# A change to a kernel

A Trainium2 kernel in raw Bass. Each change is traced through the code before it is run; then its result is given, and at the end why.

## The inputs

From the reference program:

~~~python
kernel_name = 'mk_sandwich_d1_jaxref_r8_02bf34'
~~~

The reference program's inputs, by name, type and shape:

~~~text
L0_attn_x: float32 [16, 256, 128]
L0_attn_W_in: float32 [128, 512]
L0_attn_b_in: float32 [512]
L0_attn_conv_w: float32 [256, 1, 4]
L0_attn_conv_b: float32 [256]
L0_attn_W_xp: float32 [256, 32]
L0_attn_b_xp: float32 [32]
L0_attn_W_dt: float32 [256, 256]
L0_attn_b_dt: float32 [256]
L0_attn_A_log: float32 [256, 16]
L0_attn_D_skip: float32 [256]
L0_attn_W_out: float32 [256, 128]
L0_attn_b_out: float32 [128]
L0_attn_alpha: float32 [128]
L0_attn_beta: float32 [128]
L0_ffn_weight: float32 [128, 128]
L0_ffn_bias: float32 [128]
~~~

## The kernel

This version passes the check below. Parts that the changes do not touch are left out, as marked.

~~~python
from contextlib import ExitStack
import concourse.bass as bass
from concourse import mybir
F32 = mybir.dt.float32
BF16 = mybir.dt.bfloat16
I32 = mybir.dt.int32
ALU = mybir.AluOpType
ACT = mybir.ActivationFunctionType
AX_X = mybir.AxisListType.X
ABSMAX = bass.bass_isa.ReduceOp.absmax
P = 128
DM = 128
DI = 256
HALVES = DI // P
DS = 16
TAPS = 4
L = 256
BATCH = 16
PAIR = 2
PAIRS = BATCH // PAIR
TC = L // P
CH = PAIR * TC
TOK = PAIR * L
# ... lines 24 to 30 stand in the diff
STD_EPS = 1e-6
FP8_MAX = 448.0
EXP_BITS = 0x7F800000
FP8_LEAST = 2.0 ** -6
ROUND_AT = 1.5 * 2.0 ** 20
class Pair:
    def __init__(self, value, least=None):
        self.v = value
        self.least = value if least is None else least
    def plus(self, k):
        return Pair(self.v + k, self.least + k)
    def after(self, d):
        if isinstance(self.v, int):
            return self.v >= d
        assert self.least >= d
        return True
def nth(pair, per, k):
    return pair.v * per + k
def trailing(pair, par, n, lag):
    if n >= lag:
        return pair, par, n - lag
    if not pair.after(1):
        return None
    return pair.plus(-1), 1 - par, n - lag + UNITS
def build_sandwich(nc, x, W_in, b_in, conv_w, conv_b, W_xp, b_xp, W_dt, b_dt, A_log, D_skip,
                   W_out, b_out, alpha, beta, ffn_w, ffn_b, out):
    ctx = ExitStack()
    with ctx:
        def sb(name, shape, dt=F32):
            return ctx.enter_context(nc.sbuf_tensor(name, shape, dt))
        def ps(name, shape):
# ... lines 62 to 68 stand in the diff
        w_xp = sb("w_xp", [P, HALVES, 2 * DS])
        w_out = sb("w_out", [P, HALVES, DM])
        w_ffn = sb("w_ffn", [P, DM])
        w_ffnT = sb("w_ffnT", [P, DM])
        bin_c = sb("bin_c", [P, 2 * HALVES])
        cw = sb("cw", [P, HALVES, TAPS])
        cb = sb("cb", [P, HALVES])
        bdt = sb("bdt", [P, HALVES])
        dskip = sb("dskip", [P, HALVES])
        a_log = sb("a_log", [P, HALVES, DS])
        a_exp = sb("a_exp", [P, HALVES, DS])
        a_neg = sb("a_neg", [P, HALVES, DS])
        bxp_r = sb("bxp_r", [P, 2 * DS])
        bout_r = sb("bout_r", [P, DM])
        alpha_r = sb("alpha_r", [P, DM])
        beta_r = sb("beta_r", [P, DM])
        fb_r = sb("fb_r", [P, DM])
        ident = sb("ident", [P, P])
        minus_half = sb("minus_half", [P, CH])
        half = sb("half", [P, CH])
        st = sb("st", [P, CH, 6])
# ... lines 90 to 96 stand in the diff
        cv = sb("cv", [P, HALVES, PAIR, L])
        zv = sb("zv", [P, HALVES, TOK])
        xc = sb("xc", [P, 2, HALVES, TOK])
        sz = sb("sz", [P, 2, HALVES, TOK])
        dt_v = sb("dt_v", [P, HALVES, TOK])
        dt_e = sb("dt_e", [P, HALVES, TOK])
        delta = sb("delta", [P, 2, HALVES, PAIR, L])
        u = sb("u", [P, HALVES, TOK])
# ... lines 105 to 113 left out
        yv = sb("yv", [P, HALVES, TOK])
        yg = sb("yg", [P, HALVES, TOK])
        res = sb("res", [P, CH * DM])
        nrm = sb("nrm", [P, CH * DM])
# ... lines 118 to 124 left out
        amax_p = sb("amax_p", [P, PAIRS])
# ... lines 126 to 130 left out
        wqT = sb("wqT", [P, DM], BF16)
        x_amax = sb("x_amax", [P, 1])
        x_scale = sb("x_scale", [P, 4])
        xq = sb("xq", [P, 2, TOK], BF16)
# ... lines 135 to 141 left out
        tq, mq, rq, fo = (state_flat[:, 2 * TOK * k:2 * TOK * (k + 1)].rearrange("p (r n) -> p r n", r=2)
                          for k in range(4))
        ff, fn = (term_flat[:, 2 * TOK * k:2 * TOK * (k + 1)].rearrange("p (r n) -> p r n", r=2)
# ... lines 145 to 147 left out
        fbank = ps("fbank", [P, BANK])
        bbank = ps("bbank", [P, BANK])
        dve_waited = sem("dve_waited")
# ... lines 151 to 157 stand in the diff
        consts_ready = sem("consts_ready")
        a_exp_ready = sem("a_exp_ready")
        a_neg_ready = sem("a_neg_ready")
        ln1_stats = sem("ln1_stats")
        ln1_mv = sem("ln1_mv")
        ln1_var = sem("ln1_var")
        ln1_rstd = sem("ln1_rstd")
# ... lines 165 to 170 stand in the diff
        z_ready = sem("z_ready")
        xc_ready = sem("xc_ready")
        sz_ready = sem("sz_ready")
# ... lines 174 to 180 left out
        uT_ready = sem("uT_ready")
# ... lines 182 to 188 left out
        ysum_ready = sem("ysum_ready")
        back_full = sem("back_full")
# ... lines 191 to 197 left out
        h2T_ready = sem("h2T_ready")
# ... lines 199 to 218 left out
        f_norm = sem("f_norm")
        f_out = sem("f_out")
        stored = [sem("stored_even"), sem("stored_odd")]
# ... lines 222 to 228 stand in the diff
            return t.rearrange("p (j d) -> p j d", d=DM)
        def on_chunks(row):
            return row.unsqueeze(1).to_broadcast([P, CH, row.shape[-1]])
        def column(vector):
            return vector.rearrange("(h p) -> p h", p=P)
        def row(vector):
# ... lines 235 to 258 stand in the diff
                    sp.wait_ge(f_out, nth(grp, 1, 1))
                    sp.dma_start(out_v[:, bass.ds(grp.v * CH, CH), :], chunks(fo[:, par, :])).then_inc(stored[par], 16)
            for par in range(2):
                sp.wait_ge(stored[par], 16 * PAIRS // 2)
        @block.gpsimd
        def _(pool):
# ... lines 265 to 274 stand in the diff
            def front_residual(pr, par):
                pool.wait_ge(xn_ready, nth(pr, 1, 1))
# ... lines 277 to 284 stand in the diff
                if n == 0:
                    pool.wait_ge(bc_ready, nth(pr, 3, 2))
                old = trailing(pr, par, n, DIAGS)
# ... lines 288 to 294 left out
            def add_terms(pr, par, n):
# ... lines 296 to 302 left out
                nc.gpsimd.tensor_tensor(a, a, term[:, n % TERMS, :, :, :], ALU.add).then_inc(sum_done, 1)
            def sum_states(pr, par):
                pool.wait_ge(sum_done, nth(pr, SUMS, SUMS))
                for b in range(PAIR):
                    nc.gpsimd.tensor_tensor(ysumT[:, TC * b:TC * b + TC, :], acc[:, par, b, :, 0, :],
                                            acc[:, par, b, :, 1, :], ALU.add).then_inc(ysum_ready, 1)
            def back_root(pr, k):
                pool.wait_ge(b_var, nth(pr, 3, k + 1))
                nc.gpsimd.tensor_tensor(bstd[:, :], bvar[:, :], (half if k == 0 else minus_half)[:, :], ALU.pow)\
                    .then_inc(b_root, 1)
            def slot(pr, par, front, back, units=UNITS):
                for n in range(units):
                    if units == UNITS:
                        diag_b(pr, par, n)
                    old = trailing(pr, par, n, LAG_A)
                    if old:
# ... lines 319 to 335 stand in the diff
            with pool.Fori(0, (PAIRS - 2) // 2) as i:
                for k in range(2):
                    slot(Pair(i * 2 + (1 + k), 1 + k), 1 - k, True, True)
            slot(Pair(PAIRS - 1), 1, False, True)
            slot(Pair(PAIRS), 0, False, False, LAG_A)
            sum_states(Pair(PAIRS - 1), 1)
            for k in range(3):
                back_root(Pair(PAIRS - 1), k)
            pool.wait_ge(x_local, 1)
            nc.gpsimd.partition_all_reduce(x_amax[:, :], amax_1[:, :], P, ABSMAX).then_inc(x_global, 1)
            def round_up(grp, par):
                pool.wait_ge(t_ready, nth(grp, 1, 1))
                pool.wait_ge(m_step, nth(grp, 2, 2))
                nc.gpsimd.tensor_tensor(rq[:, par, :], tq[:, par, :], mq[:, par, :], ALU.add).then_inc(r_ready, 1)
# ... lines 350 to 352 left out
            def last_sum(grp, par):
                pool.wait_ge(f_norm, nth(grp, 1, 1))
                if grp.after(2):
                    pool.wait_ge(stored[par], (grp.v - par) * 8)
                nc.gpsimd.tensor_tensor(fo[:, par, :], fn[:, par, :], x_all[:, bass.ds(grp.v * TOK, TOK)], ALU.add)\
                    .then_inc(f_out, 1)
            def tail(grp, par, new=True, old=True):
                if new:
                    round_up(grp, par)
                if old:
                    last_root(grp.plus(-1), 1 - par)
                    last_sum(grp.plus(-1), 1 - par)
# ... lines 365 to 367 left out
            with pool.Fori(1, PAIRS // 2 - 1) as i:
                for k in range(2):
                    tail(Pair(i * 2 + (1 + k), 3 + k), 1 - k)
            tail(Pair(PAIRS - 1), 1)
            tail(Pair(PAIRS), 0, new=False)
# ... lines 373 to 382 stand in the diff
                                     ACT.Identity, bias=bin_c[:, h:h + 1]).then_inc(xin_ready, 1)
            def front_silu_x(pr, par):
                act.wait_ge(conv_tap, nth(pr, 2 * TAPS, 2 * TAPS))
                if pr.after(2):
                    act.wait_ge(y_ready, nth(pr.plus(-2), 2, 2))
                nc.scalar.activation(xc[:, par, :, :], cv[:, :, :, :].rearrange("p h b t -> p h (b t)"), ACT.Silu)\
                    .then_inc(xc_ready, 1)
            def front_silu_z(pr, par):
                act.wait_ge(z_ready, nth(pr, 2, 2))
                if pr.after(2):
                    act.wait_ge(gated, nth(pr.plus(-2), 1, 1))
                nc.scalar.activation(sz[:, par, :, :], zv[:, :, :], ACT.Silu).then_inc(sz_ready, 1)
            def front_softplus(pr):
                act.wait_ge(dt_neg, nth(pr, 1, 1))
                nc.scalar.activation(dt_e[:, :, :], dt_e[:, :, :], ACT.Exp).then_inc(sp_exp, 1)
# ... lines 398 to 404 stand in the diff
                if g == 0:
                    act.wait_ge(delta_ready, nth(pr, 1, 1))
# ... lines 407 to 409 left out
                for h in range(HALVES):
                    for s in range(SG):
                        last = nc.scalar.activation(decay[:, g % DECAYS, h, :, s, 1:], delta[:, par, h, :, 1:],
                                                    ACT.Exp, scale=a_neg[:, h, SG * g + s:SG * g + s + 1])
                last.then_inc(decay_ready, 1)
            def scale_c(pr, par, n):
# ... lines 416 to 422 left out
                for c in range(TC):
                    act.wait_ge(hT_ready, nth(pr, 2 * UNITS, 2 * n + c + 1))
                    for s in range(SG):
                        dst = acc[:, par, b, c, s, :] if g == 0 else term[:, n % TERMS, c, s, :]
# ... lines 427 to 435 stand in the diff
                        exp_decay(pr, par, n // PAIR)
# ... lines 437 to 469 stand in the diff
                for k in range(2):
# ... lines 471 to 477 stand in the diff
                nc.scalar.activation(tq[:, par, :], h2T[:, bass.ds(grp.v * TOK, TOK)], ACT.Copy,
                                     scale=x_scale[:, 1:2]).then_inc(t_ready, 1)
            def last_norm(grp, par):
                act.wait_ge(f_shift, nth(grp, 1, 1))
                if grp.after(2):
                    act.wait_ge(f_out, grp.v - 1)
                for j in range(CH):
                    last = nc.scalar.activation(fn[:, par, DM * j:DM * j + DM], ff[:, par, DM * j:DM * j + DM],
                                                ACT.Identity, bias=fshift[:, par, j:j + 1],
                                                scale=frstd[:, par, j:j + 1])
                last.then_inc(f_norm, 1)
            def tail(grp, par, new=True, old=True):
                if new:
                    scale_x(grp, par)
                if old:
                    last_norm(grp.plus(-2), par)
# ... lines 494 to 498 left out
            with act.Fori(2, PAIRS // 2) as i:
                for k in range(2):
                    tail(Pair(i * 2 + k, 4 + k), k)
            tail(Pair(PAIRS), 0, new=False)
# ... lines 503 to 536 stand in the diff
                                                w_xp[:, h, :], start=(h == 0), stop=(h == HALVES - 1))
                last.then_inc(front_full, 1)
# ... lines 539 to 545 stand in the diff
                        last = nc.tensor.transpose(fbank[:, DI * jj + P * h:DI * jj + P * h + P],
                                                   u[:, h, P * j:P * j + P], ident[:, :])
                last.then_inc(front_full, 1)
            def drive_unit(pr, par, n):
                b = n % PAIR
                if n == 0:
                    pe.wait_ge(uT_ready, nth(pr, 2, 2))
                pe.wait_ge(diag_ready, nth(pr, UNITS, n + 1))
                old = trailing(pr, par, n, 2)
                for h in range(HALVES):
# ... lines 556 to 558 left out
                    for c in range(TC):
                        last = nc.tensor.matmul(dst[:, :, P * c:P * c + P], uT[:, par, TC * b + c, P * h:P * h + P],
                                                diag[:, n % DIAGS, c, :, :], start=True, stop=True)
                    last.then_inc(drive_ready, 1)
            def transpose_states(pr, par, n):
                pe.wait_ge(scan_done, nth(pr, 2 * UNITS, 2 * n + 2))
                old = trailing(pr, par, n, 1)
                for c in range(TC):
                    if old:
                        pe.wait_ge(term_ready, nth(old[0], 2 * UNITS, 2 * old[2] + c + 1))
                    for s in range(SG):
                        for h in range(HALVES):
                            last = nc.tensor.transpose(hT[:, c, DI * s + P * h:DI * s + P * h + P],
                                                       state[:, n % STATES, h, s, P * c:P * c + P], ident[:, :])
                    last.then_inc(hT_ready, 1)
            def back_y(pr, h):
                if h == 0:
                    pe.wait_ge(ysum_ready, nth(pr, 2, 2))
                bank_free(back_read, pr, h)
                for j in range(CH):
                    last = nc.tensor.transpose(bbank[:, P * j:P * j + P], ysumT[:, j, P * h:P * h + P], ident[:, :])
                last.then_inc(back_full, 1)
            def back_out(pr):
                pe.wait_ge(gated, nth(pr, 1, 1))
                bank_free(back_read, pr, 2)
                for j in range(CH):
                    for h in range(HALVES):
                        last = nc.tensor.matmul(bbank[:, DM * j:DM * j + DM], yg[:, h, P * j:P * j + P],
                                                w_out[:, h, :], start=(h == 0), stop=(h == HALVES - 1))
                last.then_inc(back_full, 1)
            def back_transpose(pr):
                pe.wait_ge(h2_ready, nth(pr, 1, 1))
                bank_free(back_read, pr, 3)
                for j in range(CH):
                    last = nc.tensor.transpose(bbank[:, P * j:P * j + P], h2[:, DM * j:DM * j + DM], ident[:, :])
                last.then_inc(back_full, 1)
            def slot(pr, par, front, back, units=UNITS):
                for n in range(units):
                    if units == UNITS:
                        drive_unit(pr, par, n)
                    old = trailing(pr, par, n, LAG_T)
                    if old:
# ... lines 601 to 633 stand in the diff
            with pe.Fori(0, (PAIRS - 2) // 2) as i:
                for k in range(2):
                    slot(Pair(i * 2 + (1 + k), 1 + k), 1 - k, True, True)
            slot(Pair(PAIRS - 1), 1, False, True)
            slot(Pair(PAIRS), 0, False, False, LAG_T)
            last_pair = Pair(PAIRS - 1)
            for h in range(HALVES):
                back_y(last_pair, h)
            back_out(last_pair)
            back_transpose(last_pair)
            def tail(grp, par):
                pe.wait_ge(xq_ready, nth(grp, 1, 1))
                if grp.after(2):
                    pe.wait_ge(f_ready, grp.v - 1)
                for j in range(CH):
                    last = nc.tensor.matmul(drive[:, par, 0, DM * j:DM * j + DM], xq[:, par, P * j:P * j + P],
                                            wqT[:, :], start=True, stop=True)
                last.then_inc(f_full, 1)
            tail(Pair(0), 0)
            tail(Pair(1), 1)
            with pe.Fori(1, PAIRS // 2) as i:
                for k in range(2):
                    tail(Pair(i * 2 + k, 2 + k), k)
# ... lines 657 to 666 stand in the diff
                dve.sem_inc(dve_waited, 1)
                for j in range(CH):
# ... lines 669 to 680 stand in the diff
            def front_conv(pr, h):
                dve.wait_ge(xin_ready, nth(pr, 2, h + 1))
                y = cv[:, h, :, :]
                nc.vector.tensor_scalar(y, xin[:, h, :, 0:L], cw[:, h, 0:1], cb[:, h:h + 1], ALU.mult, ALU.add)\
                    .then_inc(conv_tap, 1)
                for k in range(1, TAPS):
                    dve.wait_ge(conv_tap, nth(pr, 2 * TAPS, TAPS * h + k))
# ... lines 688 to 698 stand in the diff
                    dve.wait_ge(dt_ready, nth(pr, 2, 2))
# ... lines 700 to 706 stand in the diff
                    nc.vector.tensor_tensor(Bt[:, par, :, b, :, :].rearrange("p g c s -> p c g s"),
                                            bc[:, b, :, 0:DS].rearrange("p c (g s) -> p c g s", s=SG), bias, ALU.add)\
                        .then_inc(bc_ready, 1)
                nc.vector.tensor_tensor(Ct[:, par, :, :], bc[:, :, :, DS:].rearrange("p b c n -> p (b c) n"),
                                        on_chunks(bxp_r[:, DS:]), ALU.add).then_inc(bc_ready, 1)
            def front_delta(pr, par):
                dve.wait_ge(sp_log, nth(pr, 1, 1))
                d = delta[:, par, :, :, :].rearrange("p h b t -> p h (b t)")
                nc.vector.scalar_tensor_tensor(out=d, in0=dt_v[:, :, :], scalar=0.0, in1=dt_e[:, :, :],
                                               op0=ALU.max, op1=ALU.add).then_inc(delta_ready, 1)
                dve.wait_ge(delta_ready, nth(pr, 1, 1))
                nc.vector.tensor_tensor(u[:, :, :], d, xc[:, par, :, :], ALU.mult).then_inc(u_ready, 1)
            def scan_unit(pr, par, n):
# ... lines 720 to 725 left out
                for h in range(HALVES):
                    dve.wait_ge(drive_ready, nth(pr, 2 * UNITS, 2 * n + h + 1))
                    nc.vector.tensor_tensor_scan(state[:, n % STATES, h, :, :].rearrange("p s t -> p (s t)"),
                                                 decay[:, g % DECAYS, h, b, :, :].rearrange("p s t -> p (s t)"),
                                                 drive[:, n % 2, h, :], 0.0, ALU.mult, ALU.add).then_inc(scan_done, 1)
            def back_y(pr, par, h):
                dve.wait_ge(back_full, nth(pr, 4, h + 1))
                nc.vector.scalar_tensor_tensor(out=yv[:, h, :], in0=xc[:, par, h, :], scalar=dskip[:, h:h + 1],
                                               in1=bbank[:, :], op0=ALU.mult, op1=ALU.add).then_inc(y_ready, 1)
            def back_gate(pr, par):
                dve.wait_ge(y_ready, nth(pr, 2, 2))
                nc.vector.tensor_tensor(yg[:, :, :], yv[:, :, :], sz[:, par, :, :], ALU.mult).then_inc(gated, 1)
            def b_wait(pr, k):
                dve.wait_ge(b_step, nth(pr, B_STEPS, k))
            def stats_of(pr, src, k):
                for j in range(CH):
                    last = nc.vector.bn_stats(bst[:, j, :], src(j))
                last.then_inc(b_step, 1)
                b_wait(pr, k + 1)
                dve.sem_inc(dve_waited, 1)
                for j in range(CH):
                    last = nc.vector.bn_aggr(bmv[:, j, :], bst[:, j, :])
                last.then_inc(b_step, 1)
                b_wait(pr, k + 2)
            def normalize(dst, src, rs):
                for j in range(CH):
                    last = nc.vector.tensor_scalar(dst(j), src(j), bmv[:, j, 0:1], rs[:, j:j + 1],
# ... lines 753 to 756 left out
            def back_norm_a(pr, par):
                dve.wait_ge(back_full, nth(pr, 4, 3))
                dve.wait_ge(xnb_ready, nth(pr, 1, 1))
                nc.vector.tensor_tensor(res[:, :], bbank[:, :], xnb[:, par, :], ALU.add).then_inc(res_ready, 1)
                dve.wait_ge(res_ready, nth(pr, 1, 1))
                stats_of(pr, part(res), 0)
                nc.vector.tensor_scalar(bvar[:, :], bmv[:, :, 1], DM / (DM - 1.0), None, ALU.mult).then_inc(b_var, 1)
            def back_norm_b(pr):
                dve.wait_ge(b_root, nth(pr, 3, 1))
                nc.vector.tensor_scalar(bstd2[:, :], bstd[:, :], STD_EPS, None, ALU.add).then_inc(b_step, 1)
# ... lines 767 to 771 left out
                nc.vector.tensor_tensor(chunks(nrm[:, :]), chunks(nrm[:, :]), on_chunks(alpha_r[:, :]), ALU.mult)\
                    .then_inc(b_step, 1)
                b_wait(pr, 6)
                nc.vector.tensor_tensor(chunks(nrm[:, :]), chunks(nrm[:, :]), on_chunks(beta_r[:, :]), ALU.add)\
# ... lines 776 to 778 left out
                nc.vector.tensor_scalar(bvar[:, :], bmv[:, :, 1], LN_EPS, None, ALU.add).then_inc(b_var, 1)
            def back_norm_c(pr):
# ... lines 781 to 783 left out
                x1 = x_all[:, bass.ds(pr.v * TOK, TOK)]
                nc.vector.tensor_tensor(x1, x1, nrm[:, :], ALU.add).then_inc(b_step, 1)
                b_wait(pr, 11)
                dve.sem_inc(dve_waited, 1)
                stats_of(pr, lambda j: x_all[:, bass.ds(pr.v * TOK + DM * j, DM)], 11)
                nc.vector.tensor_scalar(bvar[:, :], bmv[:, :, 1], LN_EPS, None, ALU.add).then_inc(b_var, 1)
# ... lines 790 to 846 stand in the diff
                nc.vector.reciprocal(dst[:, 2:3], dst[:, 0:1]).then_inc(s, 1)
                dve.wait_ge(s, k + 2)
                nc.vector.tensor_scalar(dst[:, 1:2], dst[:, 2:3], FP8_MAX, None, ALU.mult).then_inc(s, 1)
                dve.wait_ge(s, k + 3)
            dve.wait_ge(wq_full, 1)
            nc.vector.tensor_copy(w_ffnT[:, :], bbank[:, 0:P]).then_inc(wq_T, 1)
            dve.wait_ge(wq_T, 1)
            nc.vector.tensor_reduce(wq_amax[:, :], w_ffnT[:, :], AX_X, ALU.max, apply_absolute_value=True)\
# ... lines 855 to 858 left out
            nc.vector.tensor_scalar(t, w_ffnT[:, :], wq_scale[:, 1:2], None, ALU.mult).then_inc(wq_step, 1)
# ... lines 860 to 862 left out
            nc.vector.tensor_scalar(m, m, FP8_LEAST, ROUND_AT, ALU.max, ALU.mult).then_inc(wq_step, 1)
            dve.wait_ge(wq_step, 6)
            nc.vector.tensor_tensor(r, t, m, ALU.add).then_inc(wq_step, 1)
# ... lines 866 to 868 left out
            with dve.Fori(0, (PAIRS - 2) // 2) as i:
                for k in range(2):
                    slot(Pair(i * 2 + (1 + k), 1 + k), 1 - k, True, True)
            slot(Pair(PAIRS - 1), 1, False, True)
            last_pair = Pair(PAIRS - 1)
            for h in range(HALVES):
                back_y(last_pair, 1, h)
            back_gate(last_pair, 1)
            back_norm_a(last_pair, 1)
# ... lines 878 to 884 stand in the diff
            fp8_scale(x_amax, x_scale, xs_step, 0)
            nc.vector.tensor_scalar(x_scale[:, 3:4], x_scale[:, 0:1], wq_scale[:, 0:1], 1.0 / FP8_MAX ** 2,
                                    ALU.mult, ALU.mult).then_inc(xs_step, 1)
            dve.wait_ge(xs_step, 4)
            def round_at(grp, par):
# ... lines 890 to 893 left out
                nc.vector.tensor_scalar(mq[:, par, :], mq[:, par, :], FP8_LEAST, ROUND_AT, ALU.max, ALU.mult)\
                    .then_inc(m_step, 1)
            def rounded(grp, par):
                dve.wait_ge(r_ready, nth(grp, 1, 1))
                if grp.after(2):
                    dve.wait_ge(f_full, grp.v - 1)
                nc.vector.tensor_tensor(xq[:, par, :], rq[:, par, :], mq[:, par, :], ALU.subtract).then_inc(xq_ready, 1)
            def last_stats(grp, par):
                dve.wait_ge(f_full, nth(grp, 1, 1))
                if grp.after(2):
                    dve.wait_ge(f_norm, grp.v - 1)
                nc.vector.scalar_tensor_tensor(out=chunks(ff[:, par, :]), in0=chunks(drive[:, par, 0, :]),
                                               scalar=x_scale[:, 3:4], in1=on_chunks(fb_r[:, :]),
                                               op0=ALU.mult, op1=ALU.add).then_inc(f_ready, 1)
                dve.wait_ge(f_ready, nth(grp, 1, 1))
                for j in range(CH):
                    last = nc.vector.bn_stats(fst[:, j, :], ff[:, par, DM * j:DM * j + DM])
                last.then_inc(f_stats, 1)
                dve.wait_ge(f_stats, nth(grp, 1, 1))
                dve.sem_inc(dve_waited, 1)
                for j in range(CH):
                    last = nc.vector.bn_aggr(fmv[:, j, :], fst[:, j, :])
                last.then_inc(f_mv, 1)
                dve.wait_ge(f_mv, nth(grp, 1, 1))
                nc.vector.tensor_scalar(fvar[:, :], fmv[:, :, 1], LN_EPS, None, ALU.add).then_inc(f_var, 1)
            def shift(grp, par):
                dve.wait_ge(f_rstd, nth(grp, 1, 1))
                nc.vector.scalar_tensor_tensor(out=fshift[:, par, :], in0=fmv[:, :, 0], scalar=-1.0,
                                               in1=frstd[:, par, :], op0=ALU.mult, op1=ALU.mult).then_inc(f_shift, 1)
# ... lines 923 to 960 left out
~~~

## The check

Each version is built for the chip and then run in the instruction-level simulator with its race detector on. The run must end, and the outputs must be finite and agree with the reference within bounds. A version can fail by a data race, a semaphore race, a deadlock, NaN or inf, wrong values, a read of memory that it has not written, or a refusal by the build. The simulator fills memory that was never written with NaN and refuses most reads of bytes that still belong to an earlier tile.

## Change 1, to the kernel above

~~~diff
--- before.py
+++ after.py
@@ -24,7 +24,7 @@
 SG = 2
 UNITS = (DS // SG) * PAIR
 BANK = 512
-LAG_T, LAG_C, LAG_A = 1, 2, 3
+LAG_T, LAG_C, LAG_A = 2, 3, 3
 DECAYS, DIAGS, STATES, TERMS = 2, 4, 4, 4
 SUMS = UNITS - PAIR
 LN_EPS = 1e-5
@@ -62,7 +62,7 @@
             return ctx.enter_context(nc.psum_tensor(name, shape, F32))
         def sem(name):
             return ctx.enter_context(nc.semaphore(name))
-        x_all = sb("x_all", [P, PAIRS * CH * DM])
+        x_all = sb("x_all", [P, (PAIRS + 1) * CH * DM])
         h2T = sb("h2T", [DM, PAIRS * TOK])
         w_in = sb("w_in", [P, 2 * DI])
         w_dt = sb("w_dt", [P, HALVES, DI])
@@ -90,7 +90,7 @@
         mv = sb("mv", [P, CH, 2])
         var1 = sb("var1", [P, CH])
         rstd1 = sb("rstd1", [P, CH])
-        xn = sb("xn", [P, CH * DM])
+        xn = sb("xn", [P, 2, CH * DM])
         xnb = sb("xnb", [P, 2, CH * DM])
         xnT = sb("xnT", [DM, TOK])
         xin = sb("xin", [P, HALVES, PAIR, TAPS - 1 + L])
@@ -151,7 +151,10 @@
         pool_waited = sem("pool_waited")
         x_first = sem("x_first")
         x_rest = sem("x_rest")
-        w_loaded = sem("w_loaded")
+        w_in_loaded = sem("w_in_loaded")
+        conv_loaded = sem("conv_loaded")
+        wm_loaded = sem("wm_loaded")
+        wr_loaded = sem("wr_loaded")
         zeroed = sem("zeroed")
         ident_zero = sem("ident_zero")
         ident_ready = sem("ident_ready")
@@ -165,6 +168,7 @@
         xn_ready = sem("xn_ready")
         xnb_ready = sem("xnb_ready")
         xnT_ready = sem("xnT_ready")
+        xnT_full = sem("xnT_full")
         front_full = sem("front_full")
         xin_ready = sem("xin_ready")
         conv_tap = sem("conv_tap")
@@ -222,7 +226,6 @@
         x_v = x.rearrange("b l d -> (b l) d").rearrange("(k p) d -> p k d", p=P)
         out_v = out.rearrange("b l d -> (b l) d").rearrange("(k p) d -> p k d", p=P)
         x_k = x_all[:, :].rearrange("p (k d) -> p k d", d=DM)
-        W_LOADS = 16
         B_STEPS = 13
         block = ctx.enter_context(nc.Block())
         def chunks(t):
@@ -235,24 +238,25 @@
             return vector.rearrange("(a n) -> a n", a=1).to_broadcast([P, vector.shape[0]])
         @block.sync
         def _(sp):
+            slow = dict(allow_slow_non_contiguous=True)
             sp.dma_start(x_k[:, 0:CH, :], x_v[:, 0:CH, :]).then_inc(x_first, 16)
-            sp.dma_start(w_in[:, :], W_in).then_inc(w_loaded, 16)
-            sp.dma_start(bin_c[:, :], column(b_in), allow_slow_non_contiguous=True).then_inc(w_loaded, 16)
-            sp.dma_start(cw[:, :, :], conv_w.rearrange("(h p) a k -> p h (a k)", p=P)).then_inc(w_loaded, 16)
-            sp.dma_start(cb[:, :], column(conv_b), allow_slow_non_contiguous=True).then_inc(w_loaded, 16)
-            sp.dma_start(w_dt[:, :, :], W_dt.rearrange("(h p) n -> p h n", p=P)).then_inc(w_loaded, 16)
-            sp.dma_start(bdt[:, :], column(b_dt), allow_slow_non_contiguous=True).then_inc(w_loaded, 16)
-            sp.dma_start(a_log[:, :, :], A_log.rearrange("(h p) n -> p h n", p=P)).then_inc(w_loaded, 16)
-            sp.dma_start(w_xp[:, :, :], W_xp.rearrange("(h p) n -> p h n", p=P)).then_inc(w_loaded, 16)
-            sp.dma_start(bxp_r[:, :], row(b_xp)).then_inc(w_loaded, 16)
-            sp.dma_start(dskip[:, :], column(D_skip), allow_slow_non_contiguous=True).then_inc(w_loaded, 16)
-            sp.dma_start(w_out[:, :, :], W_out.rearrange("(h p) n -> p h n", p=P)).then_inc(w_loaded, 16)
-            sp.dma_start(bout_r[:, :], row(b_out)).then_inc(w_loaded, 16)
-            sp.dma_start(alpha_r[:, :], row(alpha)).then_inc(w_loaded, 16)
-            sp.dma_start(beta_r[:, :], row(beta)).then_inc(w_loaded, 16)
-            sp.dma_start(fb_r[:, :], row(ffn_b)).then_inc(w_loaded, 16)
-            sp.dma_start(w_ffn[:, :], ffn_w).then_inc(w_loaded, 16)
-            sp.dma_start(x_k[:, CH:, :], x_v[:, CH:, :]).then_inc(x_rest, 16)
+            sp.dma_start(w_in[:, :], W_in).then_inc(w_in_loaded, 16)
+            sp.dma_start(bin_c[:, :], column(b_in), **slow).then_inc(w_in_loaded, 16)
+            sp.dma_start(cw[:, :, :], conv_w.rearrange("(h p) a k -> p h (a k)", p=P)).then_inc(conv_loaded, 16)
+            sp.dma_start(cb[:, :], column(conv_b), **slow).then_inc(conv_loaded, 16)
+            sp.dma_start(w_dt[:, :, :], W_dt.rearrange("(h p) n -> p h n", p=P)).then_inc(wm_loaded, 16)
+            sp.dma_start(bdt[:, :], column(b_dt), **slow).then_inc(wm_loaded, 16)
+            sp.dma_start(w_xp[:, :, :], W_xp.rearrange("(h p) n -> p h n", p=P)).then_inc(wm_loaded, 16)
+            sp.dma_start(bxp_r[:, :], row(b_xp)).then_inc(wm_loaded, 16)
+            sp.dma_start(a_log[:, :, :], A_log.rearrange("(h p) n -> p h n", p=P)).then_inc(wm_loaded, 16)
+            sp.dma_start(x_k[:, CH:PAIRS * CH, :], x_v[:, CH:, :]).then_inc(x_rest, 16)
+            sp.dma_start(dskip[:, :], column(D_skip), **slow).then_inc(wr_loaded, 16)
+            sp.dma_start(w_out[:, :, :], W_out.rearrange("(h p) n -> p h n", p=P)).then_inc(wr_loaded, 16)
+            sp.dma_start(bout_r[:, :], row(b_out)).then_inc(wr_loaded, 16)
+            sp.dma_start(alpha_r[:, :], row(alpha)).then_inc(wr_loaded, 16)
+            sp.dma_start(beta_r[:, :], row(beta)).then_inc(wr_loaded, 16)
+            sp.dma_start(fb_r[:, :], row(ffn_b)).then_inc(wr_loaded, 16)
+            sp.dma_start(w_ffn[:, :], ffn_w).then_inc(wr_loaded, 16)
             with sp.Fori(0, PAIRS // 2) as i:
                 for par in range(2):
                     grp = Pair(i * 2 + par, par)
@@ -265,10 +269,11 @@
             pool.memset(ident[:, :], 0.0).then_inc(ident_zero, 1)
             pool.memset(minus_half[:, :], -0.5).then_inc(consts_ready, 1)
             pool.memset(half[:, :], 0.5).then_inc(consts_ready, 1)
+            pool.memset(x_all[:, PAIRS * TOK:], 0.0).then_inc(consts_ready, 1)
             pool.wait_ge(ident_zero, 1)
             pool.affine_select(out=ident[:, :], in_=ident[:, :], compare_op=ALU.not_equal, fill=1.0, base=0,
                                pattern=[[-1, P]], channel_multiplier=1).then_inc(ident_ready, 1)
-            pool.wait_ge(consts_ready, 2)
+            pool.wait_ge(consts_ready, 3)
             def front_root(pr):
                 pool.wait_ge(ln1_var, nth(pr, 1, 1))
                 nc.gpsimd.tensor_tensor(rstd1[:, :], var1[:, :], minus_half[:, :], ALU.pow).then_inc(ln1_rstd, 1)
@@ -277,8 +282,8 @@
                 if pr.after(2):
                     pool.wait_ge(res_ready, nth(pr.plus(-1), 1, 0))
                 if not pr.after(1):
-                    pool.wait_ge(w_loaded, 16 * W_LOADS)
-                nc.gpsimd.tensor_tensor(chunks(xnb[:, par, :]), chunks(xn[:, :]), on_chunks(bout_r[:, :]), ALU.add)\
+                    pool.wait_ge(wr_loaded, 16 * 7)
+                nc.gpsimd.tensor_tensor(chunks(xnb[:, par, :]), chunks(xn[:, par, :]), on_chunks(bout_r[:, :]), ALU.add)\
                     .then_inc(xnb_ready, 1)
             def diag_b(pr, par, n):
                 g, b = n // PAIR, n % PAIR
@@ -319,17 +324,18 @@
                         add_terms(*old)
                     nxt, npar, prv, ppar = pr.plus(1), 1 - par, pr.plus(-1), 1 - par
                     if front:
-                        if n == 0:
-                            front_root(nxt)
-                        if n == 10:
+                        if n == 3:
+                            front_root(pr.plus(2))
+                        if n == 12:
                             front_residual(nxt, npar)
                     if back:
                         if n == 4:
                             sum_states(prv, ppar)
-                        if n in (8, 10, 12):
-                            back_root(prv, (n - 8) // 2)
+                        if n in (11, 13, 15):
+                            back_root(prv, (n - 11) // 2)
             front_root(Pair(0))
             front_residual(Pair(0), 0)
+            front_root(Pair(1))
             pool.wait_ge(wq_local, 1)
             nc.gpsimd.partition_all_reduce(wq_all[:, :], wq_amax[:, :], P, ABSMAX).then_inc(wq_global, 1)
             slot(Pair(0), 0, True, False)
@@ -373,10 +379,10 @@
         @block.scalar
         def _(act):
             def front_xnT(pr):
-                act.wait_ge(front_full, nth(pr, 10, 1))
+                act.wait_ge(xnT_full, nth(pr, 1, 1))
                 nc.scalar.activation(xnT[:, :], fbank[:, :], ACT.Copy).then_inc(xnT_ready, 1)
             def front_xin(pr, h):
-                act.wait_ge(front_full, nth(pr, 10, 2 + h))
+                act.wait_ge(front_full, nth(pr, 9, 1 + h))
                 if pr.after(1):
                     act.wait_ge(conv_tap, nth(pr.plus(-1), 2 * TAPS, TAPS * (h + 1)))
                 nc.scalar.activation(xin[:, h, :, TAPS - 1:], fbank[:, :].rearrange("p (b t) -> p b t", b=PAIR),
@@ -398,7 +404,7 @@
                 act.wait_ge(sp_exp, nth(pr, 1, 1))
                 nc.scalar.activation(dt_e[:, :, :], dt_e[:, :, :], ACT.Ln, bias=1.0).then_inc(sp_log, 1)
             def front_uT(pr, par, k):
-                act.wait_ge(front_full, nth(pr, 10, 9 + k))
+                act.wait_ge(front_full, nth(pr, 9, 8 + k))
                 nc.scalar.activation(uT[:, par, 2 * k:2 * k + 2, :],
                                      fbank[:, :].rearrange("p (j d) -> p j d", d=DI), ACT.Copy).then_inc(uT_ready, 1)
             def exp_decay(pr, par, g):
@@ -427,9 +433,6 @@
                         last = nc.scalar.activation(dst, hT[:, c, DI * s:DI * s + DI], ACT.Copy,
                                                     scale=Ct[:, par, TC * b + c, SG * g + s:SG * g + s + 1])
                     last.then_inc(term_ready, 1)
-            def back_h2T(pr):
-                act.wait_ge(back_full, nth(pr, 4, 4))
-                nc.scalar.activation(h2T[:, bass.ds(pr.v * TOK, TOK)], bbank[:, :], ACT.Copy).then_inc(h2T_ready, 1)
             def slot(pr, par, front, back, units=UNITS):
                 for n in range(units):
                     if units == UNITS and n % PAIR == 0:
@@ -437,33 +440,31 @@
                     old = trailing(pr, par, n, LAG_C)
                     if old:
                         scale_c(*old)
-                    nxt, npar, prv = pr.plus(1), 1 - par, pr.plus(-1)
+                    nxt, npar = pr.plus(1), 1 - par
                     if front:
-                        if n == 2:
-                            front_xnT(nxt)
-                        if n in (3, 4):
-                            front_xin(nxt, n - 3)
-                        if n == 7:
+                        if n in (1, 2):
+                            front_xin(nxt, n - 1)
+                        if n == 6:
+                            front_xnT(pr.plus(2))
                             front_silu_x(nxt, npar)
-                        if n == 8:
                             front_silu_z(nxt, npar)
                         if n == 10:
                             front_softplus(nxt)
-                        if n in (12, 13):
-                            front_uT(nxt, npar, n - 12)
-                    if back and n == 14:
-                        back_h2T(prv)
-            act.wait_ge(w_loaded, 16 * W_LOADS)
-            nc.scalar.activation(a_exp[:, :, :], a_log[:, :, :], ACT.Exp).then_inc(a_exp_ready, 1)
+                        if n in (13, 14):
+                            front_uT(nxt, npar, n - 13)
             act.wait_ge(zeroed, 2)
             front_xnT(Pair(0))
+            act.wait_ge(w_in_loaded, 16 * 2)
             for h in range(HALVES):
                 front_xin(Pair(0), h)
             front_silu_x(Pair(0), 0)
             front_silu_z(Pair(0), 0)
+            act.wait_ge(wm_loaded, 16 * 5)
+            nc.scalar.activation(a_exp[:, :, :], a_log[:, :, :], ACT.Exp).then_inc(a_exp_ready, 1)
             front_softplus(Pair(0))
             for k in range(2):
                 front_uT(Pair(0), 0, k)
+            front_xnT(Pair(1))
             act.wait_ge(a_neg_ready, 1)
             slot(Pair(0), 0, True, False)
             with act.Fori(0, (PAIRS - 2) // 2) as i:
@@ -471,7 +472,6 @@
                     slot(Pair(i * 2 + (1 + k), 1 + k), 1 - k, True, True)
             slot(Pair(PAIRS - 1), 1, False, True)
             slot(Pair(PAIRS), 0, False, False, LAG_C)
-            back_h2T(Pair(PAIRS - 1))
             def scale_x(grp, par):
                 if grp.after(2):
                     act.wait_ge(r_ready, grp.v - 1)
@@ -503,34 +503,40 @@
             tail(Pair(PAIRS + 1), 1, new=False)
         @block.tensor
         def _(pe):
-            front_read = [(xnT_ready, 1, 1), (xin_ready, 2, 1), (xin_ready, 2, 2), (z_ready, 2, 1), (z_ready, 2, 2),
+            front_read = [(xin_ready, 2, 1), (xin_ready, 2, 2), (z_ready, 2, 1), (z_ready, 2, 2),
                           (dt_ready, 2, 1), (dt_ready, 2, 2), (bc_ready, 3, 3), (uT_ready, 2, 1), (uT_ready, 2, 2)]
             back_read = [(y_ready, 2, 1), (y_ready, 2, 2), (res_ready, 1, 1), (h2T_ready, 1, 1)]
             def bank_free(reads, pr, k):
-                signal, per, count = reads[k - 1]
-                pe.wait_ge(signal, nth(pr, per, count if k else 0))
-            def front_transpose(pr):
+                if k:
+                    signal, per, count = reads[k - 1]
+                    pe.wait_ge(signal, nth(pr, per, count))
+            def front_transpose(pr, par, free=None):
                 pe.wait_ge(xn_ready, nth(pr, 1, 1))
-                bank_free(front_read, pr, 0)
-                for j in range(CH):
-                    last = nc.tensor.transpose(fbank[:, P * j:P * j + P], xn[:, DM * j:DM * j + DM], ident[:, :])
-                last.then_inc(front_full, 1)
+                if free:
+                    pe.wait_ge(*free)
+                for j in range(CH):
+                    last = nc.tensor.transpose(fbank[:, P * j:P * j + P], xn[:, par, DM * j:DM * j + DM], ident[:, :])
+                last.then_inc(xnT_full, 1)
             def front_in(pr, k):
                 if k == 0:
                     pe.wait_ge(xnT_ready, nth(pr, 1, 1))
-                bank_free(front_read, pr, 1 + k)
+                    if pr.after(1):
+                        pe.wait_ge(uT_ready, nth(pr, 2, 0))
+                bank_free(front_read, pr, k)
                 nc.tensor.matmul(fbank[:, :], w_in[:, P * k:P * k + P], xnT[:, :], start=True, stop=True)\
                     .then_inc(front_full, 1)
             def front_dt(pr, par, m):
                 if m == 0:
                     pe.wait_ge(xc_ready, nth(pr, 1, 1))
-                bank_free(front_read, pr, 5 + m)
+                if m == 0 and pr.after(1):
+                    pe.wait_ge(xnT_ready, nth(pr, 1, 2))
+                bank_free(front_read, pr, 4 + m)
                 for h in range(HALVES):
                     last = nc.tensor.matmul(fbank[:, :], w_dt[:, h, P * m:P * m + P], xc[:, par, h, :],
                                             start=(h == 0), stop=(h == HALVES - 1))
                 last.then_inc(front_full, 1)
             def front_bc(pr, par):
-                bank_free(front_read, pr, 7)
+                bank_free(front_read, pr, 6)
                 for j in range(CH):
                     for h in range(HALVES):
                         last = nc.tensor.matmul(fbank[:, 2 * DS * j:2 * DS * (j + 1)], xc[:, par, h, P * j:P * j + P],
@@ -539,7 +545,7 @@
             def front_ut(pr, k):
                 if k == 0:
                     pe.wait_ge(u_ready, nth(pr, 1, 1))
-                bank_free(front_read, pr, 8 + k)
+                bank_free(front_read, pr, 7 + k)
                 for jj in range(2):
                     j = 2 * k + jj
                     for h in range(HALVES):
@@ -601,33 +607,36 @@
                         transpose_states(*old)
                     nxt, npar, prv = pr.plus(1), 1 - par, pr.plus(-1)
                     if front:
-                        if n == 2:
-                            front_transpose(nxt)
-                        if 3 <= n < 7:
-                            front_in(nxt, n - 3)
-                        if n in (8, 9):
-                            front_dt(nxt, npar, n - 8)
-                        if n == 10:
+                        if n < 2 * HALVES:
+                            front_in(nxt, n)
+                        if n == 5:
+                            front_transpose(pr.plus(2), par, (z_ready, nth(nxt, 2, 2)))
+                        if n in (6, 7):
+                            front_dt(nxt, npar, n - 6)
+                        if n == 8:
                             front_bc(nxt, npar)
                         if n in (12, 13):
                             front_ut(nxt, n - 12)
                     if back:
-                        if n in (5, 6):
-                            back_y(prv, n - 5)
-                        if n == 8:
+                        if n in (4, 5):
+                            back_y(prv, n - 4)
+                        if n == 7:
                             back_out(prv)
-                        if n == 14:
+                        if n == 15:
                             back_transpose(prv)
             pe.wait_ge(ident_ready, 1)
-            pe.wait_ge(w_loaded, 16 * W_LOADS)
-            front_transpose(Pair(0))
+            front_transpose(Pair(0), 0)
+            pe.wait_ge(w_in_loaded, 16 * 2)
             for k in range(2 * HALVES):
                 front_in(Pair(0), k)
+            pe.wait_ge(wm_loaded, 16 * 5)
             for m in range(HALVES):
                 front_dt(Pair(0), 0, m)
             front_bc(Pair(0), 0)
             for k in range(2):
                 front_ut(Pair(0), k)
+            front_transpose(Pair(1), 1, (uT_ready, 2))
+            pe.wait_ge(wr_loaded, 16 * 7)
             nc.tensor.transpose(bbank[:, 0:P], w_ffn[:, :], ident[:, :]).then_inc(wq_full, 1)
             slot(Pair(0), 0, True, False)
             pe.wait_ge(wq_T, 1)
@@ -657,10 +666,6 @@
         @block.vector
         def _(dve):
             def front_stats(pr):
-                if not pr.after(1):
-                    dve.wait_ge(x_first, 16)
-                elif isinstance(pr.v, int) and pr.v == 1:
-                    dve.wait_ge(x_rest, 16)
                 for j in range(CH):
                     nc.vector.bn_stats(st[:, j, :], x_all[:, bass.ds(pr.v * TOK + DM * j, DM)]).then_inc(ln1_stats, 1)
                 dve.wait_ge(ln1_stats, nth(pr, CH, CH))
@@ -669,12 +674,12 @@
                     nc.vector.bn_aggr(mv[:, j, :], st[:, j, :]).then_inc(ln1_mv, 1)
                 dve.wait_ge(ln1_mv, nth(pr, CH, CH))
                 nc.vector.tensor_scalar(var1[:, :], mv[:, :, 1], LN_EPS, None, ALU.add).then_inc(ln1_var, 1)
-            def front_norm(pr):
+            def front_norm(pr, par):
                 dve.wait_ge(ln1_rstd, nth(pr, 1, 1))
-                if pr.after(1):
-                    dve.wait_ge(xnb_ready, nth(pr, 1, 0))
-                for j in range(CH):
-                    last = nc.vector.tensor_scalar(xn[:, DM * j:DM * j + DM],
+                if pr.after(2):
+                    dve.wait_ge(xnb_ready, nth(pr.plus(-1), 1, 0))
+                for j in range(CH):
+                    last = nc.vector.tensor_scalar(xn[:, par, DM * j:DM * j + DM],
                                                    x_all[:, bass.ds(pr.v * TOK + DM * j, DM)],
                                                    mv[:, j, 0:1], rstd1[:, j:j + 1], ALU.subtract, ALU.mult)
                 last.then_inc(xn_ready, 1)
@@ -688,11 +693,11 @@
                     nc.vector.scalar_tensor_tensor(out=y, in0=xin[:, h, :, k:k + L], scalar=cw[:, h, k:k + 1],
                                                    in1=y, op0=ALU.mult, op1=ALU.add).then_inc(conv_tap, 1)
             def front_z(pr, h):
-                dve.wait_ge(front_full, nth(pr, 10, 4 + h))
+                dve.wait_ge(front_full, nth(pr, 9, 3 + h))
                 nc.vector.tensor_scalar(zv[:, h, :], fbank[:, :], bin_c[:, HALVES + h:HALVES + h + 1], None, ALU.add)\
                     .then_inc(z_ready, 1)
             def front_dt(pr, m):
-                dve.wait_ge(front_full, nth(pr, 10, 6 + m))
+                dve.wait_ge(front_full, nth(pr, 9, 5 + m))
                 nc.vector.tensor_scalar(dt_v[:, m, :], fbank[:, :], bdt[:, m:m + 1], None, ALU.add)\
                     .then_inc(dt_ready, 1)
                 if m == HALVES - 1:
@@ -700,7 +705,7 @@
                     nc.vector.scalar_tensor_tensor(out=dt_e[:, :, :], in0=dt_v[:, :, :], scalar=-1.0,
                                                    in1=dt_v[:, :, :], op0=ALU.mult, op1=ALU.min).then_inc(dt_neg, 1)
             def front_bc(pr, par):
-                dve.wait_ge(front_full, nth(pr, 10, 8))
+                dve.wait_ge(front_full, nth(pr, 9, 7))
                 bc = fbank[:, 0:CH * 2 * DS].rearrange("p (b c n) -> p b c n", b=PAIR, c=TC)
                 bias = bxp_r[:, 0:DS].rearrange("p (g s) -> p g s", s=SG).unsqueeze(1).to_broadcast([P, TC, DS // SG, SG])
                 for b in range(PAIR):
@@ -790,57 +795,65 @@
             def back_norm_d(pr):
                 dve.wait_ge(b_root, nth(pr, 3, 3))
                 normalize(part(h2), lambda j: x_all[:, bass.ds(pr.v * TOK + DM * j, DM)], bstd).then_inc(h2_ready, 1)
-            def back_amax(pr):
-                dve.wait_ge(h2T_ready, nth(pr, 1, 1))
-                nc.vector.tensor_reduce(amax_p[:, bass.ds(pr.v, 1)], h2T[:, bass.ds(pr.v * TOK, TOK)], AX_X, ALU.max,
+            def back_h2T(pr):
+                dve.wait_ge(back_full, nth(pr, 4, 4))
+                nc.vector.tensor_reduce(amax_p[:, bass.ds(pr.v, 1)], bbank[:, :], AX_X, ALU.max,
                                         apply_absolute_value=True).then_inc(amax_ready, 1)
+                nc.vector.tensor_copy(h2T[:, bass.ds(pr.v * TOK, TOK)], bbank[:, :]).then_inc(h2T_ready, 1)
             def slot(pr, par, front, back):
                 for n in range(UNITS):
                     scan_unit(pr, par, n)
                     nxt, npar, prv, ppar = pr.plus(1), 1 - par, pr.plus(-1), 1 - par
                     if front:
                         if n == 0:
-                            front_stats(nxt)
-                        if n == 1:
-                            front_norm(nxt)
-                        if n in (4, 5):
-                            front_conv(nxt, n - 4)
-                        if n in (5, 6):
-                            front_z(nxt, n - 5)
-                        if n in (8, 9):
-                            front_dt(nxt, n - 8)
+                            front_stats(pr.plus(2))
+                        if n in (1, 2):
+                            front_conv(nxt, n - 1)
+                        if n in (2, 3):
+                            front_z(nxt, n - 2)
+                        if n == 3:
+                            front_norm(pr.plus(2), par)
+                        if n in (6, 7):
+                            front_dt(nxt, n - 6)
+                        if n == 8:
+                            front_bc(nxt, npar)
                         if n == 10:
-                            front_bc(nxt, npar)
-                        if n == 11:
                             front_delta(nxt, npar)
                     if back:
-                        if n in (5, 6):
-                            back_y(prv, ppar, n - 5)
+                        if n in (4, 5):
+                            back_y(prv, ppar, n - 4)
+                        if n == 5:
+                            back_gate(prv, ppar)
                         if n == 7:
-                            back_gate(prv, ppar)
-                        if n == 8:
                             back_norm_a(prv, ppar)
                         if n == 9:
                             back_norm_b(prv)
                         if n == 11:
                             back_norm_c(prv)
-                        if n == 13:
+                        if n == 14:
                             back_norm_d(prv)
                         if n == 15:
-                            back_amax(prv)
+                            back_h2T(prv)
+            dve.wait_ge(x_first, 16)
             front_stats(Pair(0))
             nc.vector.memset(xin[:, :, :, 0:TAPS - 1], 0.0).then_inc(zeroed, 1)
             nc.vector.memset(decay[:, :, :, :, :, 0:1], 0.0).then_inc(zeroed, 1)
-            front_norm(Pair(0))
-            dve.wait_ge(a_exp_ready, 1)
-            nc.vector.tensor_scalar(a_neg[:, :, :], a_exp[:, :, :], -1.0, None, ALU.mult).then_inc(a_neg_ready, 1)
+            front_norm(Pair(0), 0)
+            dve.wait_ge(conv_loaded, 16 * 2)
             for h in range(HALVES):
                 front_conv(Pair(0), h)
                 front_z(Pair(0), h)
+            dve.wait_ge(wm_loaded, 16 * 5)
             for m in range(HALVES):
                 front_dt(Pair(0), m)
+            dve.wait_ge(a_exp_ready, 1)
+            nc.vector.tensor_scalar(a_neg[:, :, :], a_exp[:, :, :], -1.0, None, ALU.mult).then_inc(a_neg_ready, 1)
             front_bc(Pair(0), 0)
             front_delta(Pair(0), 0)
+            dve.wait_ge(x_rest, 16)
+            front_stats(Pair(1))
+            front_norm(Pair(1), 1)
+            dve.wait_ge(consts_ready, 3)
             def fp8_scale(amax, dst, s, k):
                 nc.vector.tensor_scalar(dst[:, 0:1], amax[:, :], 1e-12, None, ALU.max).then_inc(s, 1)
                 dve.wait_ge(s, k + 1)
@@ -878,7 +891,7 @@
             back_norm_b(last_pair)
             back_norm_c(last_pair)
             back_norm_d(last_pair)
-            back_amax(last_pair)
+            back_h2T(last_pair)
             dve.wait_ge(amax_ready, PAIRS)
             nc.vector.tensor_reduce(amax_1[:, :], amax_p[:, :], AX_X, ALU.max).then_inc(x_local, 1)
             dve.wait_ge(x_global, 1)
~~~

### Trace

1. The diff, hunk by hunk.
- Lags: `LAG_T, LAG_C, LAG_A` become 2, 3, 3.
- `x_all` gains a ninth group; `xn` gains a parity axis.
- `w_loaded` splits into `w_in_loaded`, `conv_loaded`, `wm_loaded`, `wr_loaded`; `xnT_full` is new.
- SP: loads are reordered over those semaphores.
- Pool: memset of the ninth group, `consts_ready` 3, root and residual moved.
- ACT: `front_full` per pair goes from 10 to 9, `back_h2T` leaves, front work moves.
- PE: `front_read` loses its first entry, `bank_free` does nothing for k = 0, and `front_transpose` runs two pairs ahead with an explicit `free`.
- DVE: stats and norm run two pairs ahead, and `back_h2T` (reduce and copy from `bbank`) replaces `back_amax`.

2. Load counts. `w_in_loaded` has 2 DMAs (wait 32), `conv_loaded` 2 (32), `wm_loaded` 5: w_dt, bdt, w_xp, bxp_r, a_log (80), and `wr_loaded` 7 (112). Every wait is for a full total, as the Trainium skill on DMA semaphores requires. DVE reads `bin_c` in `front_z` after `front_full`, which PE raises after `w_in_loaded`. `dskip`, `alpha_r`, `beta_r` are read after `back_full`, which follows PE's `wr_loaded` wait. These close.

3. Does the ninth group exist before it is read? Slot 6 calls `front_stats(pr.plus(2))`, columns 4096 to 4607. `x_all` has 9*512 = 4608 columns. Pool memsets the group, and DVE runs `dve.wait_ge(consts_ready, 3)` before the slots. The x_rest DMA is bounded by `CH:PAIRS * CH`. In bounds and written. Growth is 2 KiB for each of two buffers; the total cannot be formed.

4. `front_full` counts: 4 in, 2 dt, 1 bc, 2 ut make 9. Waits are xin 1, 2; z 3, 4; dt 5, 6; bc 7; uT 8, 9. All match.

5. `fbank` reuse. In slot 0, pair 1's `front_in` k=0 waits `xnT_ready` 2 and `uT_ready` 2. Then k=1..3 wait xin 1, xin 2, z 1 of the pair. `front_transpose(Pair(2))` waits `z_ready` 4. `front_dt` m=0 waits `xnT_ready` nth(1,1,2)=3, pairs 0, 1, 2, which is the read of that transpose. m=1 waits dt 1, bc dt 2, ut bc 3, then uT 1. Before slot 0, `front_transpose(Pair(1), 1, (uT_ready, 2))` follows both reads of pair 0. Slot 6: nxt = 7 waits `xnT_ready` 9, pairs 0 to 8. Closed.

6. `xnT` and `xn`. ACT overwrites `xnT` for pair s+2 after `xnT_full`, which follows `z_ready` of s+1, hence all four matmuls. DVE writes `xn[par]` for pair s+2 after `xnb_ready` of s+1, meaning Pool has read pair s. PE's transpose of pair s lies before `front_full` values DVE has already met. Closed.

7. Does the new schedule deadlock? DVE n=3 `front_norm` needs Pool's root at n=3. Pool first adds unit 0, which needs ACT n=3, PE n=2 and scan 0. DVE n=9 `back_norm_b` needs Pool's root at n=11. That follows `add_terms` of unit 8, hence ACT n=11 and PE n=10, which need scan 8; DVE has issued scan 9. DVE n=11 needs Pool n=13 (unit 10, PE n=12, scan 10), and DVE n=14 needs Pool n=15 (unit 12, scan 12). ACT n=6 waits y and gate of pair s-1, from DVE n=4, 5. PE n=5 waits z and xn from DVE n=3. No cycle in the printed waits; some waits in `scale_c`, `add_terms` and `scan_unit` are left out.

8. Front double buffers. `front_bc` at n=8 overwrites `Ct[par]` of pair s-1, last read by ACT at n=2. DVE passed `front_full` of dt, which follows `xc_ready` from ACT n=6. `zv` is rewritten at n=2 of the next slot, after DVE met `sp_log`, later in ACT's FIFO than the silu. Closed.

9. `bbank` reuse with the k=0 wait gone. The old `bank_free(back_read, pr, 0)` took `reads[-1]`, `(h2T_ready, 1, 1)` with count 0. So `back_y(pr, 0)` waited `h2T_ready` >= pr. Now `if k:` skips it, and `back_y` waits only `ysum_ready` before its first transpose into `bbank`. What else orders DVE's reads in `back_h2T` of the pair before?

10. Middle slot, s=3. DVE ends slot 2 with `back_h2T(1)`, then issues scan unit 0 of slot 3. PE at n=2 of slot 3 runs `transpose_states` unit 0, waiting `scan_done` 3*32+2. The Trainium skill states that VectorE is strict FIFO and that a next op starts only once the pipe has emptied, so that count covers the two `bbank` reads. PE reaches `back_y(2, 0)` at n=4. Ordered. For the first `back_y`, in slot 1, `pe.wait_ge(wq_T, 1)` covers the read of the weight transpose.

11. Last trip. DVE slot 7, n=15: `scan_unit(15)` comes first, then `back_h2T(Pair(6))`, which waits `back_full` 28 and reads `bbank` by `tensor_reduce` and `tensor_copy`. There is no slot 8 on DVE. PE slot 7 n=15 ends with `back_transpose(6)`; then `slot(Pair(PAIRS), 0, False, False, LAG_T)` transposes units 14 and 15 of pair 7, waiting `scan_done` 254 and 256. Both are raised before `back_h2T(6)`. Next comes `back_y(last_pair, 0)`, waiting `ysum_ready` 16.

12. Does `ysum_ready` 16 carry the missing edge? Pool's `sum_states(Pair(7))` waits `sum_done` only. Those sums follow `term_ready` from ACT, then `hT_ready` from PE, then `scan_done` up to 256. Pool's preceding `back_root(6, 2)` waits `b_var` 21, raised in `back_norm_c(6)`, also before the read. ACT has lost its own `back_h2T`, and its printed final lagged waits use `hT_ready`. The signals after DVE's read are `amax_ready`, `h2T_ready` and then `y_ready` of pair 7, which itself needs PE's `back_y(7)`. `h2T_ready` is `reads[3]`, reached only by k=4, never called. The few omitted lines of `scale_c` and `add_terms` could add a wait, but nothing printed points to one on `h2T_ready`.

13. PE's transposes for pair 7, h=0, therefore write all 512 columns of `bbank` with no printed edge from DVE's two reads for pair 6. In time the ACT and Pool chain is likely longer than the reads, so values may come out right; a detector judging order would still report it. The Trainium skill on PSUM asks for a semaphore guard by bank between such engines.

14. Weighing. Counts, fronts, bounds and the schedule close. One fault is found: the dropped `h2T_ready` wait, covered in the loop by the next slot's scans but uncovered at the last pair. It does not depend on values or on the first trips. The forecast is a data race on `bbank`, with some doubt whether the detector reports accesses distant in time.

Verdict before the run: it fails with a data race (chance of passing: 27 in 100).

### Result

The version failed with a data race.

~~~text
PsumBankConflict: PSUM bank conflict (core 0): PE WRITE(bbank) and the earlier DVE READ(bbank) both use PSUM bank 7, partitions 0-31, and nothing orders them: the earlier instruction is DVE instruction #880 and engine PE is only synchronized with DVE instructions through #878.
Prior Instruction I-4828 : DVE TensorCopy out=[dt.float32@h2T_set+3072:[[4096, 128], [1, 512]]] in=[dt.float32@bbank_set:[[512, 128], [1, 512]]]  update:S[h2T_ready]++1
Current Instruction I-3474 :  PE Matmult wait:S[ysum_ready]>=16 out=[dt.float32@bbank_set:[[512, 128], [1, 128]]] in=[dt.float32@ident_set:[[128, 128], [1, 128]], dt.float32@ysumT_set:[[1024, 128], [1, 128]]] start_tensor_calc=True stop_tensor_calc=True is_transpose=True tile_size=(128, 128) tile_position=(0, 0) 
~~~

## Trying a fix

Steps 9 and 11 to 13 found it. PE I-3474, waiting `ysum_ready` 16, is the h = 0 transpose of `back_y(last_pair, 0)`; DVE #880 (I-4828) is the `tensor_copy` of `back_h2T(Pair(6))`, beyond PE's #878. The repair restores the dropped `h2T_ready` wait in `back_y`.

~~~diff
--- before.py
+++ after.py
@@ -581,4 +581,5 @@
                 if h == 0:
                     pe.wait_ge(ysum_ready, nth(pr, 2, 2))
+                    pe.wait_ge(h2T_ready, nth(pr, 1, 0))
                 bank_free(back_read, pr, h)
                 for j in range(CH):
~~~

For pair 7 the wait asks for `h2T_ready` 7, raised by the copy of pair 6 after the reduce on the same queue. That copy needs only `back_full` 28, which PE raises before the wait, so no cycle arises. In the loop the needed copy ends the previous DVE slot, and pair 0 waits for zero. The run had already passed the loop; what remains unseen is the tail, whose printed waits on `x_scale` and `xq_ready` look closed. Chance of passing: 89 in 100.

The patched version passed the check.

The pass confirms that the restored wait orders PE's `back_y` behind DVE's two reads; it was not run on a chip. It cures the fault and keeps the rest of the change. The wait stands in every `back_y`, though the trace finds the loop already ordered; one before the last pair's `back_y` calls would be narrower. The forecast names "waits on `x_scale`", but that is a tensor; the printed DVE waits are on `x_global` and `xs_step`. Parts of the tail are left out, so the forecast for it rested partly on lines that are not printed; only the pass settles them, in the simulator.

## Why change 1 failed

The deciding rule is in the message, and the Trainium skill on PSUM agrees: PE and DVE on one bank and quadrant need a semaphore. Before the change, k = 0 in `bank_free` took `reads[-1]` with count 0, and that wait protected these lines. On a chip an overlap raises `PSUM_COLLISION`, and the colliding reads mostly return wrong data. Whether the two meet in time is not run.

The trace in hindsight. The forecast was right. Step 12 decided it: the wait for `ysum_ready` was followed back to the last scans, and `h2T_ready` was shown to be `reads[3]`, reached only by k = 4. Recounted, 28, 254, 256, 21 and 16 hold.

One detail is doubtful, in step 7: "Pool first adds unit 0". `SUMS = UNITS - PAIR` is 14 for 16 units and `acc` is the target `if g == 0`, so unit 0 likely gets no add; the no-cycle finding stands.

Steps 7 and 12 rested on left-out lines. The result settles that those of step 12 add no covering wait; for step 7, the patched version's pass shows that they make no deadlock. Step 10 quotes the VectorE page too broadly: the page adds that a next op that is not held starts earlier, and that the drain is not a data-visibility fence. The failing run reported nothing before the last pair, so inside the loop the detector takes PE's waited `scan_done` count as covering DVE's earlier `bbank` reads. The patched version does not test that again, since its wait also stands in the loop. Step 13's timing remark is a guess, not run. The pass supports steps 2 to 8, in the simulator only.

To carry over. When a change drops a bank-free wait because later work in the loop orders the reuse, check the epilogue separately: after the last slot, trace whether a signal awaited before the next write is raised by, or after, the final reads of that PSUM bank.
